# First raw-Bass version of a two-layer pre-norm graph network: edge MLP and softmax-weighted convolution, with looped indirect gathers and scatter-adds over hand-placed semaphores

A Trainium2 kernel in raw Bass, reviewed for correctness before it was run.

## The reference

~~~python
import numpy as np
import jax
import jax.numpy as jnp
def _softmax(x, axis=-1):
    return jax.nn.softmax(x, axis=axis)
def _gelu(x):
    return jax.nn.gelu(x, approximate=True)
def _silu(x):
    return jax.nn.silu(x)
def _sigmoid(x):
    return jax.nn.sigmoid(x)
def _layernorm(x, axis=-1, eps=1e-05):
    m = jnp.mean(x, axis=axis, keepdims=True)
    v = jnp.var(x, axis=axis, keepdims=True)
    return (x - m) / jnp.sqrt(v + eps)
def _scatter_add(tgt, idx, src, axis=0):
    return tgt.at[idx].add(src)
def _segment_sum(src, seg, n):
    return jax.ops.segment_sum(src, seg, n)
kernel_name = 'mk_gnn_preln_d2_gnn_r32_623a99'
def setup_inputs(seed: int=0):
    np.random.seed(seed)
    _w = jnp.asarray
    def _rec_inputs():
        import jax
        import jax.numpy as jnp
        _gk = jax.random.key(seed)
        x = -0.000202 + 1 * jax.random.normal(jax.random.fold_in(_gk, 1), (3125, 64), jnp.float32)
        _s = jax.random.randint(jax.random.fold_in(_gk, 2), (50000,), 0, 3125, jnp.int32)
        _d = jax.random.randint(jax.random.fold_in(_gk, 3), (50000,), 0, 3125, jnp.int32)
        _loop = jnp.arange(3125, dtype=jnp.int32)
        src = jnp.concatenate([_s, _d, _loop])
        dst = jnp.concatenate([_d, _s, _loop])
        _o = jnp.argsort(dst, stable=True)
        src = src[_o]
        dst = dst[_o]
        edge_attr_64 = -8.16379e-05 + 0.999858 * jax.random.normal(jax.random.fold_in(_gk, 12), (103125, 64), jnp.float32)
        edge_weight = jax.random.uniform(jax.random.fold_in(_gk, 13), (103125,), jnp.float32, 0.0, 0.0625)
        return (x, src, dst, edge_attr_64, edge_weight)
    x, src, dst, edge_attr_64, edge_weight = _rec_inputs()
    def _L0_gnn_setup():
        import jax, jax.numpy as jnp
        import numpy as np
        N = 3125
        E = 50000
        DN = 64
        DE = 64
        def _w(k, shape):
            fan_in = shape[0]
            return jax.random.normal(k, shape, dtype=jnp.float32) / np.sqrt(fan_in)
        key = jax.random.key(seed)
        ks = jax.random.split(key, 12)
        x = jax.random.normal(ks[0], (N, DN), dtype=jnp.float32)
        e = jax.random.normal(ks[1], (E, DE), dtype=jnp.float32)
        senders = jax.random.randint(ks[2], (E,), 0, N)
        receivers = jax.random.randint(ks[3], (E,), 0, N)
        return {'x': x, 'e': e, 'senders': senders, 'receivers': receivers, 'We1': _w(ks[4], (DE + 2 * DN, DE)), 'be1': jnp.zeros((DE,), jnp.float32), 'We2': _w(ks[5], (DE, DE)), 'be2': jnp.zeros((DE,), jnp.float32), 'We3': _w(ks[6], (DE, DE)), 'be3': jnp.zeros((DE,), jnp.float32), 'Wn1': _w(ks[7], (DN + DE, DN)), 'bn1': jnp.zeros((DN,), jnp.float32), 'Wn2': _w(ks[8], (DN, DN)), 'bn2': jnp.zeros((DN,), jnp.float32), 'Wn3': _w(ks[9], (DN, DN)), 'bn3': jnp.zeros((DN,), jnp.float32)}
    _L0_gnn_all = _L0_gnn_setup()
    _L0_gnn_in = {k: v for k, v in _L0_gnn_all.items() if k in ('We1', 'be1', 'We2', 'be2', 'We3', 'be3', 'Wn1', 'bn1', 'Wn2', 'bn2', 'Wn3', 'bn3')}
    del _L0_gnn_all
    def _L1_gnn_setup():
        import jax, jax.numpy as jnp
        import numpy as np
        V = 3125
        C = 64
        D = 64
        W = 8
        DEG = 16
        E = V * DEG
        key = jax.random.key(seed)
        k = jax.random.split(key, 6)
        data = jax.random.normal(k[0], (V, C), dtype=jnp.float32)
        edge_src = jnp.repeat(jnp.arange(V, dtype=jnp.int32), DEG)
        edge_dst = jax.random.randint(k[1], (E,), 0, V, dtype=jnp.int32)
        edge_vals = jnp.full((E,), 1.0 / DEG, dtype=jnp.float32)
        var_u = 0.1 * jax.random.normal(k[2], (C, W), dtype=jnp.float32)
        var_c = 0.1 * jax.random.normal(k[3], (W,), dtype=jnp.float32)
        var_w = 0.1 * jax.random.normal(k[4], (W, C, D), dtype=jnp.float32)
        var_b = 0.1 * jax.random.normal(k[5], (D,), dtype=jnp.float32)
        return {'data': data, 'edge_src': edge_src, 'edge_dst': edge_dst, 'edge_vals': edge_vals, 'var_u': var_u, 'var_c': var_c, 'var_w': var_w, 'var_b': var_b}
    _L1_gnn_all = _L1_gnn_setup()
    _L1_gnn_in = {k: v for k, v in _L1_gnn_all.items() if k in ('var_u', 'var_c', 'var_w', 'var_b')}
    del _L1_gnn_all
    return {'x': x, 'src': src, 'dst': dst, 'edge_attr_64': edge_attr_64, 'edge_weight': edge_weight, 'L0_gnn_We1': _L0_gnn_in['We1'], 'L0_gnn_be1': _L0_gnn_in['be1'], 'L0_gnn_We2': _L0_gnn_in['We2'], 'L0_gnn_be2': _L0_gnn_in['be2'], 'L0_gnn_We3': _L0_gnn_in['We3'], 'L0_gnn_be3': _L0_gnn_in['be3'], 'L0_gnn_Wn1': _L0_gnn_in['Wn1'], 'L0_gnn_bn1': _L0_gnn_in['bn1'], 'L0_gnn_Wn2': _L0_gnn_in['Wn2'], 'L0_gnn_bn2': _L0_gnn_in['bn2'], 'L0_gnn_Wn3': _L0_gnn_in['Wn3'], 'L0_gnn_bn3': _L0_gnn_in['bn3'], 'L1_gnn_var_u': _L1_gnn_in['var_u'], 'L1_gnn_var_c': _L1_gnn_in['var_c'], 'L1_gnn_var_w': _L1_gnn_in['var_w'], 'L1_gnn_var_b': _L1_gnn_in['var_b']}
def reference(x, src, dst, edge_attr_64, edge_weight, L0_gnn_We1, L0_gnn_be1, L0_gnn_We2, L0_gnn_be2, L0_gnn_We3, L0_gnn_be3, L0_gnn_Wn1, L0_gnn_bn1, L0_gnn_Wn2, L0_gnn_bn2, L0_gnn_Wn3, L0_gnn_bn3, L1_gnn_var_u, L1_gnn_var_c, L1_gnn_var_w, L1_gnn_var_b):
    import jax
    import jax.numpy as jnp
    def _L0_gnn_ref(x, e, senders, receivers, We1, be1, We2, be2, We3, be3, Wn1, bn1, Wn2, bn2, Wn3, bn3):
        import jax, jax.numpy as jnp
        import numpy as np
        N = 3125
        E = 50000
        DN = 64
        DE = 64
        def _w(k, shape):
            fan_in = shape[0]
            return jax.random.normal(k, shape, dtype=jnp.float32) / np.sqrt(fan_in)
        h = jnp.concatenate([e, x[senders], x[receivers]], axis=-1)
        h = jax.nn.relu(h @ We1 + be1)
        h = jax.nn.relu(h @ We2 + be2)
        e_new = h @ We3 + be3
        agg = jax.ops.segment_sum(e_new, receivers, num_segments=N)
        g = jnp.concatenate([x, agg], axis=-1)
        g = jax.nn.relu(g @ Wn1 + bn1)
        g = jax.nn.relu(g @ Wn2 + bn2)
        x_new = g @ Wn3 + bn3
        return x_new
    def _L1_gnn_ref(data, edge_src, edge_dst, edge_vals, var_u, var_c, var_w, var_b):
        import jax, jax.numpy as jnp
        import numpy as np
        V = 3125
        C = 64
        D = 64
        W = 8
        DEG = 16
        E = V * DEG
        num_v = data.shape[0]
        x_u = data @ var_u
        x_v = data @ -var_u
        logits = x_u[edge_src] + x_v[edge_dst] + var_c
        q = jax.nn.softmax(logits, axis=-1)
        x_sep = data[edge_dst] * edge_vals[:, None]
        y = jnp.zeros((num_v, var_w.shape[-1]), dtype=data.dtype)
        for m in range(var_c.shape[0]):
            agg = jax.ops.segment_sum(q[:, m:m + 1] * x_sep, edge_src, num_segments=num_v)
            y = y + agg @ var_w[m]
        return y + var_b
    h = jnp.maximum(_layernorm(x, axis=-1), 0.0)
    x = x + _L0_gnn_ref(h, edge_attr_64, src, dst, L0_gnn_We1, L0_gnn_be1, L0_gnn_We2, L0_gnn_be2, L0_gnn_We3, L0_gnn_be3, L0_gnn_Wn1, L0_gnn_bn1, L0_gnn_Wn2, L0_gnn_bn2, L0_gnn_Wn3, L0_gnn_bn3)
    h = jnp.maximum(_layernorm(x, axis=-1), 0.0)
    x = x + _L1_gnn_ref(h, src, dst, edge_weight, L1_gnn_var_u, L1_gnn_var_c, L1_gnn_var_w, L1_gnn_var_b)
    return x
_drawn_inputs = setup_inputs
def setup_inputs(seed=0):
    import zlib
    import numpy as np
    out = dict(_drawn_inputs(seed))
    spreads = {'L0_gnn_be1': (0.0, 0.1),
     'L0_gnn_be2': (0.0, 0.1),
     'L0_gnn_be3': (0.0, 0.1),
     'L0_gnn_bn1': (0.0, 0.683),
     'L0_gnn_bn2': (0.0, 0.678),
     'L0_gnn_bn3': (0.0, 0.378)}
    factors = {'edge_weight': 8.0, 'L1_gnn_var_u': 8.0, 'L1_gnn_var_c': 8.0, 'L1_gnn_var_b': 2.732}
    for name, (base, spread) in spreads.items():
        noise = np.random.default_rng([zlib.crc32(name.encode()), seed]).standard_normal(out[name].shape)
        drawn = base * np.exp(spread * noise) if base else spread * noise
        out[name] = jnp.asarray(drawn.astype(out[name].dtype))
    for name, factor in factors.items():
        out[name] = (out[name] * factor).astype(out[name].dtype)
    return out
~~~

## The kernel

A first version; none has passed the check yet.

The kernel keeps node state in SBUF as 25 blocks of 125 nodes and walks the 103125 edges in 275 groups of three 125-edge tiles, double-buffered by group parity. Each group gathers projected node rows by index, does the per-edge work, and sums edges of equal key inside a tile with an equality-matrix matmul. The first edge of each key scatter-adds the sum, and duplicates go to trash rows. Linear maps are moved off the edges: We1 is split into node tables, We3 is applied after the segment sum with a count column for be3, and var_w is applied per node before the gather. Every cross-engine dependency, and every same-engine one on DVE, ACT and Pool, is carried by counted semaphores, with loop waits computed from the loop variable.

~~~python
from contextlib import ExitStack
import concourse.bass as bass
from concourse import mybir
F32 = mybir.dt.float32
I32 = mybir.dt.int32
ALU = mybir.AluOpType
ACT = mybir.ActivationFunctionType
AX_X = mybir.AxisListType.X
N = 3125
E = 103125
D = 64
M = 8
P = 125
NB = N // P
NT = E // P
TG = 3
NG = NT // TG
GE = TG * P
PAIRS = NG // 2
TRASH = N
ROWS = N + P
IC = 75
NIC = NT // IC
DC = D + 1
ZC = M * D + M
CB = 4
NCH = -(-NB // CB)
CW = CB * P
EPS = 1e-5
def chunk_blocks(c):
    return range(c * CB, min(NB, c * CB + CB))
def chunk_cols(c):
    return c * CW, min(N, c * CW + CW)
def build_gnn(nc, a, out):
    tA = nc.dram_tensor("table_src", (N, D), F32, kind="Internal").ap()
    tB = nc.dram_tensor("table_dst", (N, D), F32, kind="Internal").ap()
    tU = nc.dram_tensor("table_logit_src", (N, M), F32, kind="Internal").ap()
    tZ = nc.dram_tensor("table_value_dst", (N, ZC), F32, kind="Internal").ap()
    sum0 = [nc.dram_tensor(f"sum0_{q}", (ROWS, DC), F32, kind="Internal").ap() for q in range(TG)]
    sum1 = [nc.dram_tensor(f"sum1_{q}", (ROWS, D), F32, kind="Internal").ap() for q in range(TG)]
    with ExitStack() as ctx:
        def sb(name, shape, dt=F32):
            return ctx.enter_context(nc.sbuf_tensor(name, shape, dt))
        def sem(name):
            return ctx.enter_context(nc.semaphore(name))
        bank = [ctx.enter_context(nc.psum_tensor(f"bank{k}", [128, 512], F32)) for k in range(8)]
        ident = sb("ident", [128, 128])
        tri = sb("tri", [P, P])
        trash = sb("trash", [P, 1])
        w_ab = sb("w_ab", [DC, 2 * D])
        w_ex = sb("w_ex", [128, D])
        w2 = sb("w2", [DC, D])
        w3 = sb("w3", [DC, D])
        wn1h = sb("wn1h", [DC, D])
        wn1a = sb("wn1a", [D, D])
        wn2 = sb("wn2", [DC, D])
        wn3 = sb("wn3", [DC, D])
        w_z = sb("w_z", [D, M, D])
        w_u = sb("w_u", [DC, 2 * M])
        vb = sb("vb", [P, D])
        eps_col = sb("eps_col", [P, 1])
        raw = sb("raw", [IC, 3, NIC, P])
        rawi = sb("rawi", [IC, 2, NIC, P], I32)
        src_i = sb("src_i", [P, NT + 2 * TG], I32)
        dst_i = sb("dst_i", [P, NT + 2 * TG], I32)
        src_f = sb("src_f", [P, NT])
        dst_f = sb("dst_f", [P, NT])
        wgt = sb("wgt", [P, NT])
        x = sb("x", [P, NB, D])
        xc = sb("xc", [P, NB, D])
        h = sb("h", [P, NB, D])
        sq = sb("sq", [P, NB, D])
        st = sb("st", [P, 6, NB])
        hT = sb("hT", [DC, N])
        sT = sb("sT", [DC, N])
        nT1 = sb("nT1", [DC, N])
        nT2 = sb("nT2", [DC, N])
        ab = sb("ab", [P, NB, 2 * D])
        sm = sb("sm", [P, TG, NB, DC])
        zero = sb("zero", [P, NB + 1, DC])
        zrow = sb("zrow", [P, 2, ZC])
        urow = sb("urow", [P, NB, M])
        X = sb("X", [P, 2, TG, 2 * D])
        Y = sb("Y", [P, 2, TG, D])
        XT = sb("XT", [128, 2, GE])
        H1 = sb("H1", [DC, 2, GE])
        H2 = sb("H2", [P, 2, TG, DC])
        KB = sb("KB", [P, 2, GE], I32)
        S = sb("S", [P, 2, TG, P])
        SL = sb("SL", [P, TG, P])
        dd = sb("dd", [P, 4, TG])
        C = sb("C", [P, 2, TG, DC])
        C1 = sb("C1", [P, 2, TG, D])
        slot_s = sb("slot_s", [P, 2, TG], I32)
        slot_d = sb("slot_d", [P, 2, TG], I32)
        slot_c = sb("slot_c", [P, 2, TG], I32)
        U = sb("U", [P, 2, TG, M])
        Z = sb("Z", [P, 2, TG, ZC])
        L = sb("L", [P, 2, TG, M])
        EX = sb("EX", [P, 2, TG, M])
        r4 = sb("r4", [P, 4, TG])
        weights_in = sem("weights_in")
        idx_in = sem("idx_in")
        x_in = sem("x_in")
        const_ready = sem("const_ready")
        pool_memset = sem("pool_memset")
        dve_step = sem("dve_step")
        act_step = sem("act_step")
        pe_step = sem("pe_step")
        zero_out = sem("zero_out")
        table_out = sem("table_out")
        z_out = [sem(f"z_out{k}") for k in range(2)]
        sums_in = sem("sums_in")
        y_out = sem("y_out")
        rows_in = [[sem(f"rows_in{l}_{j}") for j in range(2)] for l in range(2)]
        gat_a = [[[sem(f"gather{l}_a{j}{q}") for q in range(TG)] for j in range(2)] for l in range(2)]
        gat_b = [[[sem(f"gather{l}_b{j}{q}") for q in range(TG)] for j in range(2)] for l in range(2)]
        scat = [[sem(f"scatter{l}_{q}") for q in range(TG)] for l in range(2)]
        retired = [sem(f"retired{l}") for l in range(2)]
        pool_go = sem("pool_go")
        slots_ready = [sem(f"slots_ready{l}") for l in range(2)]
        dve_g = [sem(f"dve_group{l}") for l in range(2)]
        act_g = [sem(f"act_group{l}") for l in range(2)]
        pe_g = [sem(f"pe_group{l}") for l in range(2)]
        D0_S, D0_SL, D0_CNT, D0_ONE, D0_OFF, D0_MUL, D0_IDX, D0_SUM, D0_C, DVE0 = *range(1, 10), 9
        A0_XT, A0_H1, A0_H2, ACT0 = 1, 2, 3, 3
        P0_T, P0_H1, P0_H2, P0_C, PE0 = 1, 2, 3, 4, 4
        (D1_S, D1_SL, D1_CNT, D1_ONE, D1_OFF, D1_MUL, D1_IDX, D1_LOG, D1_MAX, D1_SUB, D1_SUM, D1_REC, D1_QS,
         D1_QW, D1_Z, D1_C, DVE1) = *range(1, 17), 16
        A1_EXP, ACT1 = 1, 1
        P1_C, PE1 = 1, 1
        class Steps:
            def __init__(self):
                self.n, self.at = 0, {}
            def add(self, *names):
                for name in names:
                    self.n += 1
                    self.at[name] = self.n
        dv, ac, pe_ = Steps(), Steps(), Steps()
        dv.add("rawf", "ones0", "ones1", "ones2", "onesH1", "onesH2", "neg_u", "pads", "padd", "w_ex")
        for k in range(6):
            dv.add(("turned", k), ("turned_f", k))
        dv.add("mean", "xc", "sq", "var", "rstd", "norm", "relu")
        for c in range(NCH):
            dv.add(("ab", c))
        dv.add("s01", "s012")
        for c in range(NCH):
            dv.add(("agg", c))
        for c in range(NCH):
            dv.add(("x1", c))
        dv.add("mean'", "xc'", "sq'", "var'", "rstd'", "norm'", "relu'")
        for b in range(NB):
            dv.add(("z", b), ("u", b))
        dv.add("y01", "y012", "yx", "y")
        ac.add("std")
        for c in range(NCH):
            ac.add(("hT", c))
        for c in range(NCH):
            ac.add(("sT", c))
        for c in range(NCH):
            ac.add(("g1", c))
        for c in range(NCH):
            ac.add(("g2", c))
        ac.add("std'")
        for c in range(NCH):
            ac.add(("h'T", c))
        for k in range(6):
            pe_.add(("turn", k))
        for c in range(NCH):
            pe_.add(("hT", c))
        for c in range(NCH):
            pe_.add(("ab", c))
        for c in range(NCH):
            pe_.add(("sT", c))
        for s in ("agg", "g1", "g2", "x1"):
            for c in range(NCH):
                pe_.add((s, c))
        for c in range(NCH):
            pe_.add(("h'T", c))
        for b in range(NB):
            pe_.add(("z", b))
        def done_dve(eng, name):
            eng.wait_ge(dve_step, dv.at[name])
        def done_act(eng, name):
            eng.wait_ge(act_step, ac.at[name])
        def done_pe(eng, name):
            eng.wait_ge(pe_step, pe_.at[name])
        edge_in = a["edge_attr_64"]
        nodes = "(b p) f -> p b f"
        WL = 19
        block = ctx.enter_context(nc.Block())
        @block.sync
        def _(sp):
            sp.dma_start(rawi[:, 0], a["src"].rearrange("(c q p) -> q c p", q=IC, p=P)).then_inc(idx_in, 16)
            sp.dma_start(rawi[:, 1], a["dst"].rearrange("(c q p) -> q c p", q=IC, p=P)).then_inc(idx_in, 16)
            sp.dma_start(raw[:, 2], a["edge_weight"].rearrange("(c q p) -> q c p", q=IC, p=P)).then_inc(idx_in, 16)
            sp.dma_start(x[:], a["x"].rearrange(nodes, p=P)).then_inc(x_in, 16)
            We1 = a["L0_gnn_We1"]
            loads = [
                (w_ex[0:D, :], We1[0:D, :]),
                (w_ab[0:D, 0:D], We1[D:2 * D, :]),
                (w_ab[0:D, D:2 * D], We1[2 * D:3 * D, :]),
                (w_ab[D:DC, 0:D], a["L0_gnn_be1"].unsqueeze(0)),
                (w2[0:D, :], a["L0_gnn_We2"]), (w2[D:DC, :], a["L0_gnn_be2"].unsqueeze(0)),
                (w3[0:D, :], a["L0_gnn_We3"]), (w3[D:DC, :], a["L0_gnn_be3"].unsqueeze(0)),
                (wn1h[0:D, :], a["L0_gnn_Wn1"][0:D, :]), (wn1h[D:DC, :], a["L0_gnn_bn1"].unsqueeze(0)),
                (wn1a[:], a["L0_gnn_Wn1"][D:2 * D, :]),
                (wn2[0:D, :], a["L0_gnn_Wn2"]), (wn2[D:DC, :], a["L0_gnn_bn2"].unsqueeze(0)),
                (wn3[0:D, :], a["L0_gnn_Wn3"]), (wn3[D:DC, :], a["L0_gnn_bn3"].unsqueeze(0)),
                (w_z[:], a["L1_gnn_var_w"].rearrange("m c d -> c m d")),
                (w_u[0:D, M:2 * M], a["L1_gnn_var_u"]), (w_u[D:DC, M:2 * M], a["L1_gnn_var_c"].unsqueeze(0)),
                (vb[:], a["L1_gnn_var_b"].partition_broadcast(P)),
            ]
            sp.wait_ge(pool_memset, 1)
            for dst, src in loads:
                sp.dma_start(dst, src).then_inc(weights_in, 16)
            for q in range(TG):
                sp.dma_start(sum0[q].rearrange(nodes, p=P), zero[:]).then_inc(zero_out, 16)
                sp.dma_start(sum1[q].rearrange(nodes, p=P), zero[:, :, 0:D]).then_inc(zero_out, 16)
            done_dve(sp, ("ab", NCH - 1))
            sp.dma_start(tA.rearrange(nodes, p=P), ab[:, :, 0:D]).then_inc(table_out, 16)
            sp.dma_start(tB.rearrange(nodes, p=P), ab[:, :, D:2 * D]).then_inc(table_out, 16)
            def rows0(i, j):
                g = 2 * i + j
                sp.wait_ge(pe_g[0], g * PE0 + P0_T)
                sp.wait_ge(dve_g[0], g * DVE0 + D0_S)
                sp.dma_start(X[:, j, :, 0:D], edge_in[bass.ds(g * GE, GE), :].rearrange("(q p) f -> p q f", p=P)
                             ).then_inc(rows_in[0][j], 16)
                sp.dma_start(KB[:, j, :], a["dst"][bass.ds(g * GE, GE)].partition_broadcast(P)
                             ).then_inc(rows_in[0][j], 16)
            with sp.Fori(0, PAIRS) as i:
                rows0(i, 0)
                rows0(i, 1)
            rows0(PAIRS, 0)
            for q in range(TG):
                sp.wait_ge(scat[0][q], 16 * NG)
            for q in range(TG):
                sp.dma_start(sm[:, q], sum0[q][0:N, :].rearrange(nodes, p=P)).then_inc(sums_in, 16)
            for b in range(NB):
                done_dve(sp, ("u", b))
                sp.dma_start(tZ[b * P:(b + 1) * P, :], zrow[:, b % 2, :]).then_inc(z_out[b % 2], 16)
            sp.dma_start(tU.rearrange(nodes, p=P), urow[:]).then_inc(table_out, 16)
            def rows1(i, j):
                g = 2 * i + j
                sp.wait_ge(dve_g[1], g * DVE1 + D1_S)
                sp.dma_start(KB[:, j, :], a["src"][bass.ds(g * GE, GE)].partition_broadcast(P)
                             ).then_inc(rows_in[1][j], 16)
            with sp.Fori(0, PAIRS) as i:
                rows1(i, 0)
                rows1(i, 1)
            rows1(PAIRS, 0)
            for q in range(TG):
                sp.wait_ge(scat[1][q], 16 * NG)
            for q in range(TG):
                sp.dma_start(sm[:, q, :, 0:D], sum1[q][0:N, :].rearrange(nodes, p=P)).then_inc(sums_in, 16)
            done_dve(sp, "y")
            sp.dma_start(out.rearrange(nodes, p=P), h[:]).then_inc(y_out, 16)
            sp.wait_ge(y_out, 16)
        @block.gpsimd
        def _(pool):
            pool.memset(w_ab[:], 0.0)
            pool.memset(w_u[:], 0.0)
            pool.memset(zero[:], 0.0).then_inc(pool_memset, 1)
            pool.memset(ident[:], 0.0).then_inc(const_ready, 1)
            pool.wait_ge(const_ready, 1)
            pool.affine_select(out=ident[:], in_=ident[:], compare_op=ALU.not_equal, fill=1.0, base=0,
                               pattern=[[-1, 128]], channel_multiplier=1).then_inc(const_ready, 1)
            pool.wait_ge(const_ready, 2)
            pool.memset(tri[:], 1.0).then_inc(const_ready, 1)
            pool.wait_ge(const_ready, 3)
            pool.affine_select(out=tri[:], in_=tri[:], compare_op=ALU.is_gt, fill=0.0, base=0,
                               pattern=[[-1, P]], channel_multiplier=1).then_inc(const_ready, 1)
            pool.iota(trash[:], [[0, 1]], base=TRASH, channel_multiplier=1,
                      allow_small_or_imprecise_dtypes=True).then_inc(const_ready, 1)
            def gathers(l, i, j):
                g = 2 * i + j
                pool.wait_ge(slots_ready[l], g + 1)
                pool.sem_inc(pool_go, 1)
                for q in range(TG):
                    to_a = X[:, j, q, D:2 * D] if l == 0 else U[:, j, q, :]
                    to_b = Y[:, j, q, :] if l == 0 else Z[:, j, q, :]
                    pool.indirect_dma_start(to_a, None, tA if l == 0 else tU,
                                            bass.IndirectOffsetOnAxis(ap=slot_s[:, j, q:q + 1], axis=0)
                                            ).then_inc(gat_a[l][j][q], 16)
                    pool.indirect_dma_start(to_b, None, tB if l == 0 else tZ,
                                            bass.IndirectOffsetOnAxis(ap=slot_d[:, j, q:q + 1], axis=0)
                                            ).then_inc(gat_b[l][j][q], 16)
            def scatters(l, i, j):
                g = 2 * i + j
                for q in range(TG):
                    pool.wait_ge(scat[l][q], 16 * g)
                    pool.sem_inc(retired[l], 1)
                pool.wait_ge(dve_g[l], g * (DVE0, DVE1)[l] + (D0_C, D1_C)[l] + 2 * (DVE0, DVE1)[l])
                pool.sem_inc(pool_go, 1)
                for q in range(TG):
                    pool.indirect_dma_start((sum0, sum1)[l][q],
                                            bass.IndirectOffsetOnAxis(ap=slot_c[:, j, q:q + 1], axis=0),
                                            (C, C1)[l][:, j, q, :], None, compute_op=ALU.add
                                            ).then_inc(scat[l][q], 16)
            for l in range(2):
                if l == 0:
                    pool.wait_ge(table_out, 32)
                    pool.wait_ge(zero_out, 16 * 2 * TG)
                else:
                    pool.wait_ge(table_out, 48)
                    pool.wait_ge(z_out[0], 16 * (NB - NB // 2))
                    pool.wait_ge(z_out[1], 16 * (NB // 2))
                gathers(l, 0, 0)
                with pool.Fori(0, PAIRS) as i:
                    gathers(l, i, 1)
                    scatters(l, i, 0)
                    gathers(l, i + 1, 0)
                    scatters(l, i, 1)
                scatters(l, PAIRS, 0)
        @block.scalar
        def _(act):
            def norm_std(name, var):
                done_dve(act, var)
                act.activation(st[:, 2], st[:, 1], ACT.Sqrt, bias=eps_col[:, 0:1], scale=1.0 / D).then_inc(act_step, 1)
            def slots(l, i, j):
                g = 2 * i + j
                act.copy(slot_s[:, j, :], src_i[:, bass.ds(g * TG, TG)])
                act.copy(slot_d[:, j, :], dst_i[:, bass.ds(g * TG, TG)]).then_inc(slots_ready[l], 1)
            norm_std("std", "var")
            for c in range(NCH):
                lo, hi = chunk_cols(c)
                done_pe(act, ("hT", c))
                act.copy(hT[0:D, lo:hi], bank[c % 2][0:D, 0:hi - lo]).then_inc(act_step, 1)
            def group0(i, j):
                g = 2 * i + j
                act.wait_ge(pe_g[0], (g + 2) * PE0 + P0_T)
                act.copy(XT[:, j, :], bank[j][:, 0:GE]).then_inc(act_g[0], 1)
                slots(0, i + 1, j)
                act.wait_ge(pe_g[0], (g + 2) * PE0 + P0_H1)
                act.activation(H1[0:D, j, :], bank[2 + j][0:D, 0:GE], ACT.Relu).then_inc(act_g[0], 1)
                act.wait_ge(pe_g[0], (g + 2) * PE0 + P0_H2)
                act.activation(H2[:, j, :, 0:D], bank[4 + j][0:P, 0:TG * D].rearrange("p (q f) -> p q f", q=TG),
                               ACT.Relu).then_inc(act_g[0], 1)
            act.sem_inc(act_g[0], 2 * ACT0)
            act.sem_inc(act_g[1], 2 * ACT1)
            done_dve(act, "padd")
            done_dve(act, ("turned_f", 5))
            slots(0, 0, 0)
            slots(0, 0, 1)
            with act.Fori(0, PAIRS) as i:
                group0(i, 0)
                group0(i, 1)
            group0(PAIRS, 0)
            for c in range(NCH):
                lo, hi = chunk_cols(c)
                done_pe(act, ("sT", c))
                act.copy(sT[:, lo:hi], bank[c % 2][0:DC, 0:hi - lo]).then_inc(act_step, 1)
            for s, to in (("g1", nT1), ("g2", nT2)):
                for c in range(NCH):
                    lo, hi = chunk_cols(c)
                    done_pe(act, (s, c))
                    act.activation(to[0:D, lo:hi], bank[c % 2][0:D, 0:hi - lo], ACT.Relu).then_inc(act_step, 1)
            norm_std("std'", "var'")
            for c in range(NCH):
                lo, hi = chunk_cols(c)
                done_pe(act, ("h'T", c))
                act.copy(hT[0:D, lo:hi], bank[c % 2][0:D, 0:hi - lo]).then_inc(act_step, 1)
            def group1(i, j):
                g = 2 * i + j
                act.wait_ge(dve_g[1], (g + 2) * DVE1 + D1_SUB)
                act.activation(EX[:, j], L[:, j], ACT.Exp).then_inc(act_g[1], 1)
                act.wait_ge(pe_g[1], (g + 2) * PE1 + P1_C)
                slots(1, i + 1, j)
            slots(1, 0, 0)
            slots(1, 0, 1)
            with act.Fori(0, PAIRS) as i:
                group1(i, 0)
                group1(i, 1)
            group1(PAIRS, 0)
        @block.vector
        def _(dve):
            def step(ins):
                ins.then_inc(dve_step, 1)
            def layer_norm(t):
                step(dve.tensor_reduce(st[:, 0], x[:], AX_X, ALU.add))
                done_dve(dve, "mean" + t)
                step(dve.scalar_tensor_tensor(out=xc[:], in0=st[:, 0].unsqueeze(2).to_broadcast([P, NB, D]),
                                              scalar=-1.0 / D, in1=x[:], op0=ALU.mult, op1=ALU.add))
                done_dve(dve, "xc" + t)
                step(dve.tensor_tensor(sq[:], xc[:], xc[:], ALU.mult))
                done_dve(dve, "sq" + t)
                step(dve.tensor_reduce(st[:, 1], sq[:], AX_X, ALU.add))
                done_act(dve, "std" + t)
                step(dve.reciprocal(st[:, 3], st[:, 2]))
                done_dve(dve, "rstd" + t)
                step(dve.tensor_tensor(h[:], xc[:], st[:, 3].unsqueeze(2).to_broadcast([P, NB, D]), ALU.mult))
                done_dve(dve, "norm" + t)
                step(dve.tensor_scalar(h[:], h[:], 0.0, None, ALU.max))
            dve.memset(eps_col[:], EPS)
            dve.wait_ge(idx_in, 48)
            step(dve.tensor_copy(raw[:, 0:2], rawi[:]))
            step(dve.memset(hT[D:DC, :], 1.0))
            step(dve.memset(nT1[D:DC, :], 1.0))
            step(dve.memset(nT2[D:DC, :], 1.0))
            step(dve.memset(H1[D:DC, :, :], 1.0))
            step(dve.memset(H2[:, :, :, D:DC], 1.0))
            dve.wait_ge(weights_in, 16 * WL)
            step(dve.tensor_scalar(w_u[0:D, 0:M], w_u[0:D, M:2 * M], -1.0, None, ALU.mult))
            step(dve.memset(src_i[:, NT:], 0))
            step(dve.memset(dst_i[:, NT:], 0))
            dve.wait_ge(const_ready, 2)
            step(dve.tensor_copy(w_ex[D:2 * D, :], ident[D:2 * D, D:2 * D]))
            for k in range(6):
                what, half = k // 2, k % 2
                lo, hi = (0, 6 * IC) if half == 0 else (6 * IC, NT)
                done_pe(dve, ("turn", k))
                t = (src_i, dst_i, wgt)[what]
                tf = (src_f, dst_f, wgt)[what]
                step(dve.tensor_copy(t[:, lo:hi], bank[2 + k][0:P, 0:hi - lo]))
                if what == 2:
                    done_dve(dve, ("turned", k))
                step(dve.tensor_copy(tf[:, lo:hi], bank[2 + k][0:P, 0:hi - lo]))
            dve.wait_ge(x_in, 16)
            layer_norm("")
            for c in range(NCH):
                b = chunk_blocks(c)
                done_pe(dve, ("ab", c))
                step(dve.tensor_copy(ab[:, b[0]:b[-1] + 1, :],
                                     bank[c % 2][0:P, 0:len(b) * 2 * D].rearrange("p (b f) -> p b f", f=2 * D)))
            dve.sem_inc(dve_g[0], 2 * DVE0)
            dve.sem_inc(dve_g[1], 2 * DVE1)
            dve.wait_ge(const_ready, 5)
            def equal_rows(l, i, j, keys):
                g = 2 * i + j
                base, s = (g + 2) * (DVE0, DVE1)[l], dve_g[l]
                kf = keys[:, bass.ds(g * TG, TG)]
                dve.wait_ge(rows_in[l][j], (i + 1) * (32, 16)[l])
                dve.wait_ge(pe_g[l], (g + 1) * (PE0, PE1)[l])
                dve.tensor_tensor(S[:, j], KB[:, j, :].rearrange("p (q f) -> p q f", q=TG),
                                  kf.unsqueeze(2).to_broadcast([P, TG, P]), ALU.is_equal).then_inc(s, 1)
                dve.wait_ge(s, base + D0_S)
                dve.tensor_tensor(SL[:], S[:, j], tri[:].unsqueeze(1).to_broadcast([P, TG, P]),
                                  ALU.mult).then_inc(s, 1)
                dve.wait_ge(s, base + D0_SL)
                dve.tensor_reduce(dd[:, 0], SL[:], AX_X, ALU.add).then_inc(s, 1)
                dve.wait_ge(s, base + D0_CNT)
                dve.tensor_scalar(dd[:, 1], dd[:, 0], 1.0, None, ALU.min).then_inc(s, 1)
                dve.tensor_scalar(dd[:, 2], kf, -1.0, trash[:, 0:1], ALU.mult, ALU.add).then_inc(s, 1)
                dve.wait_ge(s, base + D0_OFF)
                dve.tensor_tensor(dd[:, 3], dd[:, 1], dd[:, 2], ALU.mult).then_inc(s, 1)
                dve.wait_ge(s, base + D0_MUL)
                dve.wait_ge(retired[l], TG * g)
                dve.tensor_tensor(slot_c[:, j, :], dd[:, 3], kf, ALU.add).then_inc(s, 1)
            def group0(i, j):
                g = 2 * i + j
                base = (g + 2) * DVE0
                equal_rows(0, i, j, dst_f)
                for q in range(TG):
                    dve.wait_ge(gat_a[0][j][q], (i + 1) * 16)
                    dve.wait_ge(gat_b[0][j][q], (i + 1) * 16)
                dve.tensor_tensor(X[:, j, :, D:2 * D], X[:, j, :, D:2 * D], Y[:, j], ALU.add).then_inc(dve_g[0], 1)
                dve.wait_ge(pe_g[0], (g + 2) * PE0 + P0_C)
                dve.tensor_copy(C[:, j], bank[6 + j][0:P, 0:TG * DC].rearrange("p (q f) -> p q f", q=TG)
                                ).then_inc(dve_g[0], 1)
            with dve.Fori(0, PAIRS) as i:
                group0(i, 0)
                group0(i, 1)
            group0(PAIRS, 0)
            dve.wait_ge(sums_in, 16 * TG)
            step(dve.tensor_tensor(sm[:, 0], sm[:, 0], sm[:, 1], ALU.add))
            done_dve(dve, "s01")
            step(dve.tensor_tensor(sm[:, 0], sm[:, 0], sm[:, 2], ALU.add))
            for c in range(NCH):
                lo, hi = chunk_cols(c)
                done_pe(dve, ("agg", c))
                step(dve.tensor_copy(nT2[0:D, lo:hi], bank[2 + c % 2][0:D, 0:hi - lo]))
            for c in range(NCH):
                b = chunk_blocks(c)
                done_pe(dve, ("x1", c))
                step(dve.tensor_tensor(x[:, b[0]:b[-1] + 1, :], x[:, b[0]:b[-1] + 1, :],
                                       bank[4 + c % 2][0:P, 0:len(b) * D].rearrange("p (b f) -> p b f", f=D), ALU.add))
            done_dve(dve, ("x1", NCH - 1))
            layer_norm("'")
            for b in range(NB):
                done_pe(dve, ("z", b))
                if b >= 2:
                    dve.wait_ge(z_out[b % 2], 16 * (b // 2))
                step(dve.tensor_copy(zrow[:, b % 2, 0:M * D], bank[2 * (b % 2)][0:P, :]))
                dve.tensor_copy(urow[:, b, :], bank[2 * (b % 2) + 1][0:P, M:2 * M])
                step(dve.tensor_copy(zrow[:, b % 2, M * D:], bank[2 * (b % 2) + 1][0:P, 0:M]))
            def group1(i, j):
                g = 2 * i + j
                base, s = (g + 2) * DVE1, dve_g[1]
                equal_rows(1, i, j, src_f)
                for q in range(TG):
                    dve.wait_ge(gat_a[1][j][q], (i + 1) * 16)
                    dve.wait_ge(gat_b[1][j][q], (i + 1) * 16)
                dve.tensor_tensor(L[:, j], U[:, j], Z[:, j, :, M * D:], ALU.add).then_inc(s, 1)
                dve.wait_ge(s, base + D1_LOG)
                dve.tensor_reduce(r4[:, 0], L[:, j], AX_X, ALU.max).then_inc(s, 1)
                dve.wait_ge(s, base + D1_MAX)
                dve.tensor_tensor(L[:, j], L[:, j], r4[:, 0].unsqueeze(2).to_broadcast([P, TG, M]),
                                  ALU.subtract).then_inc(s, 1)
                dve.wait_ge(act_g[1], (g + 2) * ACT1 + A1_EXP)
                dve.tensor_reduce(r4[:, 1], EX[:, j], AX_X, ALU.add).then_inc(s, 1)
                dve.wait_ge(s, base + D1_SUM)
                dve.reciprocal(r4[:, 2], r4[:, 1]).then_inc(s, 1)
                dve.wait_ge(s, base + D1_REC)
                dve.tensor_tensor(r4[:, 3], r4[:, 2], wgt[:, bass.ds(g * TG, TG)], ALU.mult).then_inc(s, 1)
                dve.wait_ge(s, base + D1_QS)
                dve.tensor_tensor(EX[:, j], EX[:, j], r4[:, 3].unsqueeze(2).to_broadcast([P, TG, M]),
                                  ALU.mult).then_inc(s, 1)
                dve.wait_ge(s, base + D1_QW)
                for q in range(TG):
                    zq = Z[:, j, q, 0:M * D].rearrange("p (m f) -> p m f", m=M)
                    last = dve.tensor_tensor(zq, zq, EX[:, j, q].unsqueeze(2).to_broadcast([P, M, D]), ALU.mult)
                last.then_inc(s, 1)
                dve.wait_ge(pe_g[1], (g + 2) * PE1 + P1_C)
                dve.tensor_copy(C1[:, j], bank[6 + j][0:P, 0:TG * D].rearrange("p (q f) -> p q f", q=TG)
                                ).then_inc(s, 1)
            with dve.Fori(0, PAIRS) as i:
                group1(i, 0)
                group1(i, 1)
            group1(PAIRS, 0)
            dve.wait_ge(sums_in, 32 * TG)
            step(dve.tensor_tensor(h[:], sm[:, 0, :, 0:D], sm[:, 1, :, 0:D], ALU.add))
            done_dve(dve, "y01")
            step(dve.tensor_tensor(h[:], h[:], sm[:, 2, :, 0:D], ALU.add))
            done_dve(dve, "y012")
            step(dve.tensor_tensor(h[:], h[:], vb[:].unsqueeze(1).to_broadcast([P, NB, D]), ALU.add))
            done_dve(dve, "yx")
            step(dve.tensor_tensor(h[:], h[:], x[:], ALU.add))
        @block.tensor
        def _(pe):
            def turn_nodes(name, from_, width, act_name):
                for c in range(NCH):
                    if c >= 2:
                        done_act(pe, (act_name, c - 2))
                    for n, b in enumerate(chunk_blocks(c)):
                        last = pe.transpose(bank[c % 2][0:width, n * P:(n + 1) * P], from_(b), ident[0:P, 0:P])
                    last.then_inc(pe_step, 1)
            pe.wait_ge(const_ready, 2)
            done_dve(pe, "rawf")
            for k in range(6):
                what, half = k // 2, k % 2
                for n, c in enumerate(range(0, 6) if half == 0 else range(6, NIC)):
                    last = pe.transpose(bank[2 + k][0:P, n * IC:(n + 1) * IC], raw[:, what, c, :], ident[0:IC, 0:IC])
                last.then_inc(pe_step, 1)
            done_dve(pe, "relu")
            turn_nodes("hT", lambda b: h[:, b, :], D, "hT")
            done_act(pe, ("hT", NCH - 1))
            for c in range(NCH):
                if c >= 2:
                    done_dve(pe, ("ab", c - 2))
                for n, b in enumerate(chunk_blocks(c)):
                    last = pe.matmul(bank[c % 2][0:P, n * 2 * D:(n + 1) * 2 * D], hT[:, b * P:(b + 1) * P], w_ab[:],
                                     start=True, stop=True)
                last.then_inc(pe_step, 1)
            done_dve(pe, ("ab", NCH - 1))
            pe.sem_inc(pe_g[0], 2 * PE0)
            pe.sem_inc(pe_g[1], 2 * PE1)
            def group0(i, j):
                g = 2 * i + j
                pe.wait_ge(rows_in[0][j], (i + 1) * 32)
                pe.wait_ge(dve_g[0], (g + 2) * DVE0 + D0_SUM)
                for q in range(TG):
                    last = pe.transpose(bank[j][:, q * P:(q + 1) * P], X[:, j, q, :], ident[0:P, 0:P])
                last.then_inc(pe_g[0], 1)
                pe.wait_ge(act_g[0], (g + 2) * ACT0 + A0_XT)
                pe.matmul(bank[2 + j][0:D, 0:GE], w_ex[:], XT[:, j, :], start=True, stop=True).then_inc(pe_g[0], 1)
                pe.wait_ge(act_g[0], (g + 2) * ACT0 + A0_H1)
                for q in range(TG):
                    last = pe.matmul(bank[4 + j][0:P, q * D:(q + 1) * D], H1[:, j, q * P:(q + 1) * P], w2[:],
                                     start=True, stop=True)
                last.then_inc(pe_g[0], 1)
                pe.wait_ge(act_g[0], (g + 2) * ACT0 + A0_H2)
                for q in range(TG):
                    last = pe.matmul(bank[6 + j][0:P, q * DC:(q + 1) * DC], S[:, j, q, :], H2[:, j, q, :],
                                     start=True, stop=True)
                last.then_inc(pe_g[0], 1)
            with pe.Fori(0, PAIRS) as i:
                group0(i, 0)
                group0(i, 1)
            group0(PAIRS, 0)
            done_dve(pe, "s012")
            turn_nodes("sT", lambda b: sm[:, 0, b, :], DC, "sT")
            done_act(pe, ("sT", NCH - 1))
            for c in range(NCH):
                lo, hi = chunk_cols(c)
                if c >= 2:
                    done_dve(pe, ("agg", c - 2))
                pe.matmul(bank[2 + c % 2][0:D, 0:hi - lo], w3[:], sT[:, lo:hi], start=True, stop=True
                          ).then_inc(pe_step, 1)
            done_dve(pe, ("agg", NCH - 1))
            for c in range(NCH):
                lo, hi = chunk_cols(c)
                if c >= 2:
                    done_act(pe, ("g1", c - 2))
                pe.matmul(bank[c % 2][0:D, 0:hi - lo], wn1h[:], hT[:, lo:hi], start=True, stop=False)
                pe.matmul(bank[c % 2][0:D, 0:hi - lo], wn1a[:], nT2[0:D, lo:hi], start=False, stop=True
                          ).then_inc(pe_step, 1)
            done_act(pe, ("g1", NCH - 1))
            for c in range(NCH):
                lo, hi = chunk_cols(c)
                if c >= 2:
                    done_act(pe, ("g2", c - 2))
                pe.matmul(bank[c % 2][0:D, 0:hi - lo], wn2[:], nT1[:, lo:hi], start=True, stop=True
                          ).then_inc(pe_step, 1)
            done_act(pe, ("g2", NCH - 1))
            for c in range(NCH):
                if c >= 2:
                    done_dve(pe, ("x1", c - 2))
                for n, b in enumerate(chunk_blocks(c)):
                    last = pe.matmul(bank[4 + c % 2][0:P, n * D:(n + 1) * D], nT2[:, b * P:(b + 1) * P], wn3[:],
                                     start=True, stop=True)
                last.then_inc(pe_step, 1)
            done_dve(pe, "relu'")
            turn_nodes("h'T", lambda b: h[:, b, :], D, "h'T")
            done_act(pe, ("h'T", NCH - 1))
            for b in range(NB):
                if b >= 2:
                    done_dve(pe, ("u", b - 2))
                pe.matmul(bank[2 * (b % 2)][0:P, :], hT[0:D, b * P:(b + 1) * P],
                          w_z[:].rearrange("c m d -> c (m d)"), start=True, stop=True)
                pe.matmul(bank[2 * (b % 2) + 1][0:P, 0:2 * M], hT[:, b * P:(b + 1) * P], w_u[:],
                          start=True, stop=True).then_inc(pe_step, 1)
            done_dve(pe, ("u", NB - 1))
            def group1(i, j):
                g = 2 * i + j
                pe.wait_ge(dve_g[1], (g + 2) * DVE1 + D1_Z)
                for q in range(TG):
                    for m in range(M):
                        last = pe.matmul(bank[6 + j][0:P, q * D:(q + 1) * D], S[:, j, q, :],
                                         Z[:, j, q, m * D:(m + 1) * D], start=(m == 0), stop=(m == M - 1))
                last.then_inc(pe_g[1], 1)
            with pe.Fori(0, PAIRS) as i:
                group1(i, 0)
                group1(i, 1)
            group1(PAIRS, 0)
NAMES = ["x", "src", "dst", "edge_attr_64", "edge_weight", "L0_gnn_We1", "L0_gnn_be1", "L0_gnn_We2", "L0_gnn_be2",
         "L0_gnn_We3", "L0_gnn_be3", "L0_gnn_Wn1", "L0_gnn_bn1", "L0_gnn_Wn2", "L0_gnn_bn2", "L0_gnn_Wn3",
         "L0_gnn_bn3", "L1_gnn_var_u", "L1_gnn_var_c", "L1_gnn_var_w", "L1_gnn_var_b"]
def kernel(**inputs):
    import numpy as _np
    import concourse.bacc as _bacc
    from concourse import mybir as _mybir
    from concourse.bass_utils import run_bass_kernel_spmd as _run
    nc = _bacc.Bacc("TRN2", target_bir_lowering=False, num_devices=1)
    arrays, aps = {}, {}
    for name in NAMES:
        v = _np.ascontiguousarray(inputs[name])
        arrays[f"in_{name}"] = v
        aps[name] = nc.dram_tensor(f"in_{name}", v.shape, _mybir.dt.from_np(v.dtype), kind="ExternalInput").ap()
    out = nc.dram_tensor("out_0", (N, D), _mybir.dt.float32, kind="ExternalOutput").ap()
    build_gnn(nc, aps, out)
    r = _run(nc, [arrays], core_ids=[0])
    return r.results[0]["out_0"]
~~~

## The check

The check is the build for the chip, then a run in the instruction-level simulator with its race detector on. The run must end, and the outputs must be finite and agree with the reference within bounds. The ways it can end:

A. it passes
B. a data race: two accesses to the same memory (SBUF, PSUM or DRAM) that nothing orders, a PSUM bank conflict among them
C. a semaphore race: a wait that different increments can meet, or an increment or clear that is not ordered with a wait and can change what the wait sees
D. deadlock or hang: instructions wait on each other for ever, whether the build finds the cycle, the simulator stops, or the run times out
E. NaN or inf turns up in an output or on the way
F. wrong values: finite, but they differ from the reference by more than the check allows
G. a read of memory that was never written or still holds another tile's data, or an access out of bounds
H. the build refuses the kernel: no space, an operand or instruction that the hardware rules do not allow, or a check of the builder such as low-precision accumulation
I. the chip stops the program with an error

## The review, before the run

**Loop counters.** `dve_g`, `act_g` and `pe_g` start at two groups' worth through `sem_inc`, so group g ends at (g+3)·K.
- Layer 0 on DVE emits seven increments in `equal_rows`, plus SUM and C, which makes 9 = DVE0. Layer 1 emits 7+9 = 16 = DVE1.
- PE emits 4 and 1, and ACT emits 3 and 1. All match the constants.
- The step lists for `dve_step`, `act_step` and `pe_step` follow emission order, including the (z,u) pairs and the unlisted `urow` copy between them.
- `weights_in` counts 19 loads, equal to WL.

**Buffers reused in flight, layer 0.**
- X edge columns and KB: `rows0` waits for P0_T and D0_S of g-2.
- X gathered columns, Y and slot_s/slot_d: the gather of g+2 waits on `slots_ready`. ACT raises it only after P0_T(g), which follows SUM(g), which waited for both gathers.
- S: DVE waits `(g + 1) * PE0`, which is all of PE group g-2.
- XT, H1 and H2: the PE step that ACT waits for comes after PE's last read from g-2.
- slot_c and C: `retired >= 3g` means `scatters(g-1)` was entered, so scatter g-2 has landed. That is exactly the same-parity owner.

**Layer 1.** U and Z are refilled only after P1_C(g). KB waits on D1_S. EX is rewritten after D1_SUB(g), which follows the Z product of g-2. The first slot_c write is covered because `sums_in` follows the `scat[0]` waits.

**Scatter-add.** Each q has its own DRAM sum, and each scatter waits for `scat[l][q] >= 16*g`, so accumulates never overlap. `tri` keeps j < p, so only the lowest partition of a key stays in place. Other edges go to N+p, which is distinct per partition and below ROWS = 3250. All 26 blocks are zeroed, and Pool waits for `zero_out` 96.

**Deadlock.** Pool runs gathers(g), scatters(g-1), gathers(g+1), scatters(g). IDX(g) needs only entry to scatters(g-1), and that entry needs gathers(g), whose slots come from group g-2. No cycle appears. The tail group 274 is peeled on every engine.

**PSUM.**
- The eight tensors are exactly the eight banks.
- Banks j, 2+j and 4+j are re-entered only after PE saw ACT's evacuation. Bank 6+j is re-entered after SUM or Z of g, which follows C of g-2.
- The m-accumulation for one q stops before the next q's start clears the bank's written bits, so nothing is lost.
- The node phases trail by two chunks with matching waits. The z phase uses pairs 0/1 and 2/3 under `("u", b - 2)`.

**Semaphore sharing.** `rows_in[0][j]` carries two DMAs and is waited at multiples of 32. The next pair is issued only after both waiters have passed. `z_out` is split by parity (13 and 12). The `table_out` 48 increment can only come after Pool passed 32.

**Indices and uninitialised data.** Slot prefetch reaches column 830 = NT+5, and those pads are memset. Row D of w_ab and w_u has its unloaded half memset. Ones rows and columns precede every use. Turn halves are 450 and 375 columns, both written in full.

**Same-engine hazards.** Dependent DVE pairs have waits. ONE and OFF are independent, and the wait on OFF covers both.

**Space.** The tensors sum to about 206,000 bytes per partition. The Trainium skill (SBUF page) gives about 208 KiB usable, or 212,992 bytes. It fits with roughly 7 KB left.

**Numerics.** Everything is fp32. Indices stay below 3251 and are exact. Softmax subtracts the max, and variance is the mean of squares of centred x.

**Least trust.** The least certain place is `equal_rows`: the int32 KB is compared with an fp32 key, and its waits take register values. Close behind are the unsignalled instructions that rely on in-order completion, such as the `urow` copy and the first slot copy. The tight SBUF budget is the other build risk. None of these shows a concrete fault.

A 0.62, B 0.09, C 0.06, D 0.04, E 0.02, F 0.05, G 0.03, H 0.08, I 0.01

Forecast: A.

## The result

The version passed the check.

## Why

No earlier try and no run with a part left out is shown. What holds the kernel together is read from its lines, and the run says only that the whole passed.

**Slots and scatter payload.** `slot_c[:, j]` and `C[:, j]` return to use two groups later. `scatters` waits `pool.wait_ge(scat[l][q], 16 * g)` and then raises `retired` once per q. When DVE passes `dve.wait_ge(retired[l], TG * g)`, Pool has entered scatters(g-1), so all scatters up to g-2 have landed. A bound of `TG * (g - 1)` would prove only g-3, and DVE could overwrite the indices of a scatter in flight (not run).

**Overlapping accumulates.** The same `scat` wait keeps one accumulate at a time on each `sum0[q]` or `sum1[q]`. The Trainium skill (DMA page) says an accumulate reads its destination and writes later with nothing holding the bytes, so without that wait additions could be lost.

**Gather buffers.** ACT calls `slots(0, i + 1, j)` only after waiting for P0_T of g. The transposes wait for D0_SUM, and DVE waits for all six gathers of g before that sum. So X's gathered columns, Y and the index slots are free before group g+2 may fill them. In layer 1 ACT waits for P1_C. Pool's order gives a second guard in both layers: it issues the gathers of g+2 after `scatters` of g, which waits for the C copy of g. Calling `slots` right after the exponential would remove the first guard, but Z would still be held by the second (not run).

**S.** DVE waits `(g + 1) * (PE0, PE1)[l]`, the end of PE group g-2. DVE had already waited for that value before copying the C result of g-2, so the line restates an order that program order and the earlier wait already give.

**Bank 6+j.** PE has no wait named for the copy out of this bank. It waits for `(g + 2) * DVE0 + D0_SUM`, or the D1_Z value in layer 1. DVE counts in order, so that value includes the C copy of g-2. Moving that copy behind the SUM of g would remove the protection, while a trip in mid-loop would still raise the same number of steps (not run).

**Counts.** Nine and sixteen DVE steps, four and one PE steps, and three and one ACT steps match the constants. The presets of two groups make `(g + 2) * K + step` exact from g = 0. One missing or extra increment would shift every later trip.

**Duplicates.** `compare_op=ALU.is_gt` keeps only earlier partitions, so the first edge of a key keeps its row and the others go to N+p. With `is_ge` every edge would count itself and all would go to the trash rows, leaving the sums at zero.

**Bias be3.** The ones column of H2 makes C carry a count. After the transpose that count multiplies the be3 row of `w3`, which is what adding be3 to each edge before the sum gives.

**Pads and space.** The last prefetch is for group 276, columns 828 to 830, inside the 831 columns whose tail is memset. The SBUF tensors add to about 206,000 bytes per partition.

The evidence does not settle which waits are needed. It does not explain `pool_go`, which nothing waits on, or why DVE reads `retired` rather than `scat`. It gives no size for the error, only that it lay within bounds.

## On a chip

The Trainium skill (ScalarE page) says exp and sqrt come from tables that are not fp32-exact; the pass shown gives no error size, so the margin is open. Speed, and how the indirect accumulating DMAs behave in flight, were not run on a chip. The code does order successive accumulates into each sum by a completion wait.

## The review in hindsight

The forecast was right. What decided it was turning each register-valued wait into a group number. "`retired >= 3g` means `scatters(g-1)` was entered, so scatter g-2 has landed" closes the riskiest reuse, and "Bank 6+j is re-entered after SUM or Z of g, which follows C of g-2" finds a guard that is not written as one.

Three small points remain. For S the review cites "DVE waits `(g + 1) * PE0`", which is true. DVE had already waited for the same number before its C copy of g-2, so that line repeats an order already given. The review also passes over `pool_go`, which is raised in `gathers` and `scatters` and waited on nowhere; a semaphore inventory should say so. Reuse of the `gat_a` and `gat_b` semaphores is not named either, though the review's slot argument covers it. None of this touches the forecast.

## What to carry to other kernels

In a hand-synchronised double-buffered loop, rewrite each wait value as "which group, which step" and check that it names the last user of the same parity. Look also for guards carried by a later step of the same in-order engine, because reordering that engine's work can remove them while the counts per trip still match. For scatter-adds, check that destinations are unique within one DMA and that a completion wait separates successive DMAs to the same rows.
